# A change to a kernel

A Trainium2 kernel in raw Bass. Each change is traced through the code before it is run; then its result is given, and at the end why.

## The inputs

From the reference program:

~~~python
kernel_name = 'mk_seq_preln_d2_jaxref_r8_cf7c97'
~~~

The reference program's inputs, by name, type and shape:

~~~text
L0_attn_hidden_states: float32 [1, 1024, 512]
L0_attn_in_proj_w: float32 [10304, 512]
L0_attn_conv_weight: float32 [6144, 4]
L0_attn_conv_bias: float32 [6144]
L0_attn_dt_bias: float32 [64]
L0_attn_A_log: float32 [64]
L0_attn_D: float32 [64]
L0_attn_norm_weight: float32 [4096]
L0_attn_out_proj_w: float32 [512, 4096]
L0_ffn_gate_qweight: int32 [64, 1376]
L0_ffn_gate_scales: float32 [4, 1376]
L0_ffn_gate_qzeros: int32 [4, 172]
L0_ffn_gate_g_idx: int32 [512]
L0_ffn_up_qweight: int32 [64, 1376]
L0_ffn_up_scales: float32 [4, 1376]
L0_ffn_up_qzeros: int32 [4, 172]
L0_ffn_up_g_idx: int32 [512]
L0_ffn_down_qweight: int32 [172, 512]
L0_ffn_down_scales: float32 [10, 512]
L0_ffn_down_qzeros: int32 [10, 64]
L0_ffn_down_g_idx: int32 [1376]
L1_attn_Wq: float32 [512, 16, 32]
L1_attn_bq: float32 [16, 32]
L1_attn_Wk: float32 [512, 16, 8]
L1_attn_bk: float32 [16, 8]
L1_attn_Wv: float32 [512, 16, 8]
L1_attn_bv: float32 [16, 8]
L1_ffn_W_base: float32 [512, 512]
L1_ffn_b_base: float32 [512]
L1_ffn_W_router: float32 [8, 512]
L1_ffn_A: float32 [8, 16, 512]
L1_ffn_B: float32 [8, 512, 16]
~~~

## The kernel

This version passes the check below. Parts that the changes do not touch are left out, as marked.

~~~python
from contextlib import ExitStack
import math
import numpy as np
import concourse.bass as bass
from concourse import mybir
F32 = mybir.dt.float32
F32R = mybir.dt.float32r
BF16 = mybir.dt.bfloat16
I32 = mybir.dt.int32
U32 = mybir.dt.uint32
ALU = mybir.AluOpType
ACT = mybir.ActivationFunctionType
AX = mybir.AxisListType
P = 128
L = 1024
D = 512
KT = D // P
HALF = L // 2
NC = L // P
CH = NC // 2
H = 64
HD = 64
G = 8
HG = H // G
GW = HG * HD
NS = 128
TAPS = 4
TILES = GW // P + 2
TB, TC = TILES - 2, TILES - 1
WT = TILES + KT + GW // P
RAW = 4
# ... lines 32 to 40 left out
GU = D // GRP
GD = INTER // GRP
NI = NT * P
# ... lines 44 to 46 left out
NGI = 2 * D // P
NGD = NI // P
# ... lines 49 to 51 left out
def wait(eng, sem, count):
    if isinstance(count, int) and count <= 0:
        return
    eng.wait_ge(sem, count)
# ... lines 56 to 64 left out
        last = pe.matmul(out, lhs(k)[1], rhs(k)[0], start=False, stop=(k == k_tiles - 1))
    return last
def mixer(nc, io, ctx, up, x_res, ident, xn_hi, xn_lo, mean_var2, rstd2, q_prep):
# ... lines 68 to 74 left out
    w_raw = sb("w_raw", [P, RAW, 512])
# ... lines 76 to 81 left out
    norm_w = sb("norm_scale", [P, G, GW // P])
# ... lines 83 to 122 left out
    p_tile, p_gate, p_d0, p_d1 = pb("p_tile"), pb("p_gate"), pb("p_d0"), pb("p_d1")
    p_x, p_in, p_y, p_gb = pb("p_x"), pb("p_in"), pb("p_y"), pb("p_gb")
# ... lines 125 to 129 left out
    s_raw = [sem(f"s_raw{i}") for i in range(RAW)]
# ... lines 131 to 138 left out
    l2_st, l2_var, l2_rs, l2_xn, l2_tr, l2_hi, l2_lo = (
        sem(f"l2_{k}") for k in ("st", "var", "rs", "xn", "tr", "hi", "lo"))
    s_xt, s_gb, s_d, s_prj, s_gate, s_ss, s_out, s_inter, s_intra, s_stn = (
        sem(f"pe_{k}") for k in ("xt", "gb", "d", "prj", "gate", "ss", "out", "inter", "intra", "stn"))
    s_xs, s_e, s_ec, s_cin, s_xc, s_sg, s_zhi, s_sq, s_whi = (
        sem(f"act_{k}") for k in ("xs", "e", "ec", "cin", "xc", "sg", "zhi", "sq", "whi"))
    s_head = sem("ve_head")
    s_gm, s_m, s_tap, s_zlo, s_res, s_t, s_y, s_z, s_stu, s_v, s_wloo = (
        sem(f"ve_{k}") for k in ("gm", "m", "tap", "zlo", "res", "t", "y", "z", "stu", "v", "wloo"))
    s_xdt, s_xw, s_xd, s_std, s_txd, s_rs, s_wlo, s_sum = (
        sem(f"pool_{k}") for k in ("xdt", "xw", "xd", "std", "txd", "rs", "wlo", "sum"))
    MADE_IN = [(0, 1), (2, 3), (4,), (5,)]
    TAPPED = [TAPS, 2 * (TAPS - 1)]
    def tapped(g, hf, j):
        return (g * 2 + hf) * TILES * TAPPED[0] + (g * TILES + hf * j) * (TAPPED[1] - TAPPED[0]) + j * TAPPED[0]
    def hi_of(w):
        return wc_hi[:, w, :] if w < TILES else wr_hi[:, w - TILES, :]
    def lo_of(w):
        return wc_lo[:, w, :] if w < TILES else wr_lo[:, w - TILES, :]
    def k_part(a, k):
        return a[:, k * P:(k + 1) * P]
    ROWS_IN = {4: (0, 1), 5: (2, 3), 6: (4,), 7: (5,)}
    p_row = [p_tile, p_d1, p_tile, p_d1, p_tile, p_tile, p_d1, p_y]
    def rows_in(last, c):
        return ROWS_IN.get(c, ()) if last else ()
# ... lines 164 to 170 stand in the diff
        return (p_tile, p_gate)[j in (1, 3)]
# ... lines 172 to 181 stand in the diff
        if w < 0:
            g, w = g - 1, w + WT
        if w in VE_LO:
# ... lines 185 to 193 stand in the diff
        return w_raw[:, w % RAW, :]
    def raw_ready(eng, g, w):
        if is_zero(g) and TILES <= w < TILES + KT:
            eng.wait_ge(s_graw, 16 * KT)
        else:
            loads = g * len(range(w % RAW, WT, RAW)) + w // RAW + (1 if is_zero(g) and w < TILES else 0)
            eng.wait_ge(s_raw[w % RAW], 16 * loads)
    def half_cols(hf):
        return slice(hf * HALF, (hf + 1) * HALF)
    def conv_tiles(g, last, c):
        def made(c):
# ... lines 205 to 207 left out
            return [(half * TILES + j, g + c // CH, j, 1 - c // CH) for j in MADE_IN[c % CH]]
        return (made(c - 1)[1:] if c % CH else []), made(c)[:1], made(c)[1:]
    def heads(k, c):
        return head_g[:, k, c, :].unsqueeze(2).broadcast_to([P, HG, HD])
    def gate_tile(g, last, c):
        if c < CH:
            return g, c, 1
        return None if last else (g + 1, c - CH, 0)
    def by_tile(ap):
        return ap.rearrange("p (j t) -> p j t", j=GW // P)
    def by_col(ap):
        return ap.unsqueeze(2).broadcast_to([P, GW // P, P])
# ... lines 220 to 239 left out
    def sync(sp):
# ... lines 241 to 248 left out
        sp.dma_start(norm_w[:], io["norm_w"]).then_inc(s_const, 16)
# ... lines 250 to 255 left out
        def load_w(g, w):
# ... lines 257 to 260 left out
            split, count = lo_count(g, before)
            wait(sp, split, at(sp, count))
            sp.dma_start(w_raw[:, w % RAW, :], w_rows[bass.ds(row, P), :]).then_inc(s_raw[w % RAW], 16)
# ... lines 264 to 276 left out
        for j in range(KT):
            sp.dma_start(raw_of(0, TILES + j), w_rows[(TILES + j) * P:(TILES + j + 1) * P, :]).then_inc(s_graw, 16)
# ... lines 279 to 315 left out
            sp.dma_start(q_prep["gi_d"], q_index_f[:, NGI:]).then_inc(s_q_out, 16)
        def tables():
            sp.wait_ge(s_q_out, 16 * (2 * PART + 4))
# ... lines 319 to 325 stand in the diff
            for w in range(TILES + KT, WT):
                load_w(g, w)
        out_weights(0)
# ... lines 329 to 334 left out
    def gpsimd(pool):
        def small_operands():
# ... lines 337 to 339 left out
            pool.tensor_tensor(q_rest, q_raw, q_parts[0], ALU.subtract).then_inc(s_q_op, 1)
# ... lines 341 to 343 left out
            pool.tensor_tensor(q_rest, q_rest, q_parts[1], ALU.subtract).then_inc(s_q_op, 1)
            pool.wait_ge(s_q_op, 4)
            pool.tensor_copy(q_parts[2], q_rest).then_inc(s_q_op, 1)
        def group(g, last):
# ... lines 348 to 354 stand in the diff
                    pool.tensor_tensor(by_head(state_dec[:]), by_head(state[:]), heads(ETOT, c), ALU.mult)\
# ... lines 356 to 361 stand in the diff
                if c < NC - 1:
                    wait(pool, s_stn, st)
                    pool.tensor_tensor(by_head(x_w[:]), by_head(xs[:]), heads(DTW, c), ALU.mult)\
                        .then_inc(s_xw, 1)
                wait(pool, s_intra, n)
                pool.tensor_tensor(by_head(x_dt[:]), by_head(xs[:]), heads(DT, c), ALU.mult)\
                    .then_inc(s_xdt, 1)
                wait(pool, s_y, n)
                pool.tensor_tensor(by_tile(x_d[:]), xbc[:, 0:GW // P, c * P:(c + 1) * P], by_col(d_g[:]), ALU.mult)\
                    .then_inc(s_xd, 1)
                splits = () if last else SPLIT_IN.get(c, ())
                for w in splits:
                    if w in POOL_LO:
# ... lines 375 to 390 stand in the diff
                    up.zeros(pool)
        def sum_squares(m):
            pool.wait_ge(s_sq, m + 1)
            pool.tensor_tensor(squares[:, 0:2 * P], squares[:, 0:2 * P], squares[:, 2 * P:4 * P], ALU.add)\
                .then_inc(s_sum, 1)
            pool.wait_ge(s_sum, 2 * m + 1)
            pool.tensor_tensor(squares[:, 0:P], squares[:, 0:P], squares[:, P:2 * P], ALU.add).then_inc(s_sum, 1)
        def rstd_of(k):
            pool.wait_ge(l2_var, 2 * (k + 1))
            pool.tensor_tensor(rstd2[:, k:k + 1], rstd2[:, k:k + 1], m_half[:], ALU.pow).then_inc(l2_rs, 1)
        def norm(m, slot):
            pool.wait_ge(s_v, m + 1)
            pool.tensor_tensor(g_rstd[:, slot:slot + 1], ssv[:, slot:slot + 1], m_half[:], ALU.pow).then_inc(s_rs, 1)
        def w_rest(g, w):
# ... lines 405 to 425 stand in the diff
        with pool.Fori(1, G - 1) as g:
            group(g, False)
        group(G - 1, True)
        rstd_of(NC - 2)
        sum_squares(LAST)
        up.rest(pool, 0, 0, 0)
        norm(LAST, (NC - 1) % 2)
        up.rest(pool, 0, 1, 1)
        rstd_of(NC - 1)
    def scalar(act):
        def w_round(g, w):
            raw_ready(act, g, w)
            if w < TILES + KT:
                act.activation(hi_of(w), raw_of(g, w), ACT.Copy).then_inc(s_whi, 1)
            else:
                k = w - TILES - KT
                act.activation(hi_of(w), w_raw[:, w % RAW, :], ACT.Copy, scale=norm_w[:, bass.ds(g, 1), k])\
                    .then_inc(s_whi, 1)
        def tile_in(T, g, j, bank=None):
# ... lines 445 to 447 left out
            act.activation(conv[:, j % 2, :], p[:], ACT.Identity, bias=conv_w[:, bass.ds(g, 1), j, TAPS],
                           scale=conv_w[:, bass.ds(g, 1), j, TAPS - 1]).then_inc(s_cin, 1)
        def tile_silu(T, g, j, hf):
            act.wait_ge(s_tap, tapped(g, hf, j) + TAPPED[hf])
            act.activation(xbc[:, j, half_cols(hf)], conv[:, j % 2, :], ACT.Silu).then_inc(s_xc, 1)
        def z_round(m, p):
            act.wait_ge(s_z, m + 1)
            wait(act, s_out, m)
# ... lines 456 to 460 left out
        def gate_silu(T, j, hf, p=p_gate):
            act.wait_ge(s_gate, T + 1)
            act.activation(gate[hf][:, j, :], p[:], ACT.Silu).then_inc(s_sg, 1)
        def group(g, last):
            for c in range(NC):
                n = g * NC + c
                left, now, later = conv_tiles(g, last, c)
# ... lines 468 to 473 left out
                for k, p in enumerate((p_d0, p_d1)):
                    act.activation(em[:, c % 2, k * 512:(k + 1) * 512], p[:], ACT.Exp).then_inc(s_e, 1)
                if c > 0:
                    act.activation(e_cum[:], p_in[:], ACT.Exp).then_inc(s_ec, 1)
                for k in rows_in(last, c):
                    row_round(k)
                for T, tg, j, _ in now:
                    tile_in(T, tg, j)
                for w in splits:
# ... lines 483 to 502 stand in the diff
            act.activation(xn_hi[:, :, c * P:(c + 1) * P], (p_x, p_in)[c % 2][:].rearrange("p (k t) -> p k t", k=KT),
# ... lines 504 to 510 stand in the diff
        act.activation(t_e, t_v, ACT.Abs).then_inc(dt_ac, 1)
        act.wait_ge(dt_ac, 1)
        act.activation(t_e, t_e, ACT.Exp, scale=-1.0).then_inc(dt_ac, 1)
# ... lines 514 to 517 left out
        act.activation(t_rem, t_r, ACT.Exp, scale=-1.0).then_inc(dt_ac, 1)
        tile_in(0, 0, 0, p_tile)
        tile_in(1, 0, 1, p_d1)
        gate_silu(0, 0, 0)
        gate_silu(1, 1, 0, p_in)
        act.wait_ge(dt_tp, 3)
        act.activation(by_half(dtw_t), transposed(p_gb), ACT.Exp).then_inc(dt_ac, 1)
        act.activation(by_half(etot_t), transposed(p_d0), ACT.Exp).then_inc(dt_ac, 1)
        for j in range(TILES):
            tile_silu(j, 0, j, 0)
            if j == 0:
                gate_silu(2, 2, 0, p_x)
            if j + 2 < TILES:
                tile_in(j + 2, 0, j + 2, (p_tile, p_d1)[j % 2])
        gate_silu(3, 3, 0)
# ... lines 533 to 536 left out
        up.round_w(act, 0, 0, 0)
        row_round(NC - 2)
        up.round_w(act, 0, 1, 1)
        row_round(NC - 1)
    def vector(ve):
        def tile_taps(T, g, j, hf, steps, bank=None):
            p = bank_of(j) if bank is None else bank
            s = j % 2
            base = tapped(g, hf, j)
            for k in steps:
                if k == 0:
                    ve.wait_ge(s_cin, T + 1)
                wait(ve, s_tap, base + k)
                if k < TAPS - 1:
                    tap = TAPS - 2 - k
                    sh = TAPS - 1 - tap
                    ve.scalar_tensor_tensor(out=conv[:, s, sh:], in0=p[:, 0:HALF - sh],
                                            scalar=conv_w[:, bass.ds(g, 1), j, tap],
                                            in1=conv[:, s, sh:], op0=ALU.mult, op1=ALU.add).then_inc(s_tap, 1)
                elif hf == 0:
                    ve.tensor_copy(halo[:, j, :], p[:, HALF - TAPS + 1:]).then_inc(s_tap, 1)
                else:
                    tap = k - TAPS + 1
                    sh = TAPS - 1 - tap
                    ve.scalar_tensor_tensor(out=conv[:, s, 0:sh], in0=halo[:, j, tap:],
                                            scalar=conv_w[:, bass.ds(g, 1), j, tap],
                                            in1=conv[:, s, 0:sh], op0=ALU.mult, op1=ALU.add).then_inc(s_tap, 1)
        def variance(m, slot, ss):
            ve.wait_ge(s_ss, m + 1)
            wait(ve, s_rs, m - 1)
            ve.tensor_scalar(ssv[:, slot:slot + 1], ss, 1.0 / GW, EPS, ALU.mult, ALU.add)\
                .then_inc(s_v, 1)
        def z_rest(m, p):
# ... lines 570 to 576 stand in the diff
            ve.scalar_tensor_tensor(out=x_res[:, c, :], in0=p[:], scalar=g_rstd[:, c % 2:c % 2 + 1],
                                    in1=x_res[:, c, :], op0=ALU.mult, op1=ALU.add).then_inc(s_res, 1)
        def w_rest(g, w):
            ve.wait_ge(s_whi, hi_count(g, w))
            raw, hi, lo = w_raw[:, w % RAW, :], hi_of(w).bitcast(F32), lo_of(w)
            if w < TILES + KT:
                ve.tensor_tensor(lo, raw, hi, ALU.subtract).then_inc(s_wloo, 1)
            else:
                ve.scalar_tensor_tensor(out=lo, in0=raw, scalar=norm_w[:, bass.ds(g, 1), w - TILES - KT],
                                        in1=hi, op0=ALU.mult, op1=ALU.subtract).then_inc(s_wloo, 1)
        def row_stats(k):
            ve.wait_ge(s_res, (G - 1) * NC + k + 1)
            ve.bn_stats(stats[:, k, :], x_res[:, k, :]).then_inc(l2_st, 1)
            ve.wait_ge(l2_st, k + 1)
            ve.bn_aggr(mean_var2[:, k, :], stats[:, k, :]).then_inc(l2_var, 1)
            ve.wait_ge(l2_var, 2 * k + 1)
            ve.tensor_scalar(rstd2[:, k:k + 1], mean_var2[:, k, 1:2], EPS, None, ALU.add).then_inc(l2_var, 1)
        def row_norm(k):
            ve.wait_ge(l2_rs, k + 1)
            wait(ve, l2_tr, k - 1)
            ve.tensor_scalar(up.rows[:, k % 2, :], x_res[:, k, :], mean_var2[:, k, 0:1], rstd2[:, k:k + 1],
                             ALU.subtract, ALU.mult).then_inc(l2_xn, 1)
        def row_rest(k):
            ve.wait_ge(l2_hi, k + 1)
            ve.tensor_tensor(xn_lo[:, :, k * P:(k + 1) * P], p_row[k][:].rearrange("p (k t) -> p k t", k=KT),
                             xn_hi[:, :, k * P:(k + 1) * P].bitcast(F32), ALU.subtract).then_inc(l2_lo, 1)
        def zero_bits():
            words, one_in_pack = (a.rearrange("p (n i) -> p n i", i=PACK) for a in (q_zero, q_zero4))
            ve.wait_ge(s_q_in, 16 * 4)
            ve.tensor_tensor(one_in_pack, words, q_shift.unsqueeze(1).broadcast_to([P, (NSC + NSD) // PACK, PACK]),
# ... lines 607 to 611 left out
        def group_index():
            index = ((slice(0, NGI), GU), (slice(NGI, NGI + NGD), GD))
            for cols, groups in index:
                ve.tensor_scalar(q_index_f[:, cols], q_index[:, cols], 0.0, float(groups), ALU.is_lt, ALU.mult)\
# ... lines 616 to 619 left out
            for cols, groups in index:
                ve.tensor_scalar(q_index_f[:, cols], q_index_f[:, cols], 0.0, float(groups - 1), ALU.max, ALU.min)\
                    .then_inc(s_q_i, 1)
        def group(g, last):
            wait(ve, s_xd, g * NC)
            for k, a in enumerate((dt_t, dtw_t, etot_t)):
                ve.tensor_scalar(head_g[:, k, :, :], a[:, :, bass.ds(g * HG, HG)], 1.0, None, ALU.mult)\
                    .then_inc(s_head, 1)
            ve.tensor_scalar(d_g[:], d_b[:, bass.ds(g * (GW // P), GW // P)], 1.0, None, ALU.mult).then_inc(s_head, 1)
            for c in range(NC):
                n = g * NC + c
                st = g * (NC - 1) + c
                first = isinstance(g, int) and n == 0
                left, now, later = conv_tiles(g, last, c)
                tail = last and c >= CH
                ve.wait_ge(s_gb, n + 1)
                wait(ve, s_m, 2 * n)
# ... lines 637 to 645 stand in the diff
                for k in range(2):
                    ve.wait_ge(s_e, 2 * n + k + 1)
                    m = em[:, c % 2, k * 512:(k + 1) * 512].rearrange("p (h t) -> p h t", h=HG // 2)
                    ve.tensor_tensor(m, m, gm.unsqueeze(1).broadcast_to([P, HG // 2, P]), ALU.mult)\
# ... lines 650 to 658 stand in the diff
                    wait(ve, s_z, n)
                    ve.tensor_tensor(y[:], p_in[:], e_cum[:], ALU.mult).then_inc(s_t, 1)
                if c < NC - 1:
                    ve.wait_ge(s_stn, st + 1)
                    wait(ve, s_stu, st)
                    if c > 0:
                        ve.wait_ge(s_std, g * (NC - 2) + c)
                        ve.tensor_tensor(state[:], p_x[:], state_dec[:], ALU.add).then_inc(s_stu, 1)
# ... lines 667 to 676 stand in the diff
                    ve.wait_ge(s_txd, st)
                    ve.tensor_tensor(y[:], y[:], p[:], ALU.add).then_inc(s_y, 1)
                else:
                    ve.wait_ge(s_xd, n + 1)
                    wait(ve, s_sq, n)
                    wait(ve, s_z, n)
                    ve.tensor_tensor(y[:], x_d[:], p[:], ALU.add).then_inc(s_y, 1)
                ve.wait_ge(s_y, n + 1)
# ... lines 685 to 697 stand in the diff
                    group_index()
                if last and 0 < c < CH:
                    row_stats(c - 1)
                if last and c == NC - 2:
# ... lines 702 to 713 stand in the diff
                             xn_hi[:, :, c * P:(c + 1) * P].bitcast(F32), ALU.subtract).then_inc(ln_lo, 1)
        for c in range(NC + 3):
            if c < NC:
                ve.wait_ge(s_x[c], 16)
                ve.bn_stats(stats[:, c, :], x_res[:, c, :]).then_inc(ln_st, 1)
            if 2 <= c < NC + 2:
                ve.wait_ge(ln_rs, c)
                wait(ve, ln_tr, c - 3)
                ve.tensor_scalar(xnt[:, c % 2, :], x_res[:, c - 2, :], mean_var[:, c - 2, 0:1],
                                 rstd[:, c - 2:c - 1], ALU.subtract, ALU.mult).then_inc(ln_xn, 1)
# ... lines 724 to 733 left out
            if c == CH + 1:
                ve.tensor_copy(hi_of(WT - 1), w_dt[:]).then_inc(dt_ve, 1)
                ve.memset(t_mask, 1.0).then_inc(dt_ve, 1)
                ve.wait_ge(dt_ve, 2)
                ve.tensor_tensor(lo_of(WT - 1), w_dt[:], hi_of(WT - 1).bitcast(F32), ALU.subtract)\
                    .then_inc(s_split_dt, 1)
                ve.memset(t_mask[:, 0:HALF:P], 0.0).then_inc(s_split_dt, 1)
        for a in range(2):
            rows = slice(a * H, (a + 1) * H)
            ve.wait_ge(dt_mm, a + 1)
            ve.tensor_scalar(t_v[rows], (p_d0, p_d1)[a][rows, :], head_c[rows, 0:1], None, ALU.add)\
# ... lines 745 to 751 left out
        ve.tensor_tensor(t_dt, t_e, t_dt, ALU.subtract).then_inc(dt_ve, 1)
        ve.wait_ge(dt_ve, 8)
        ve.wait_ge(dt_ac, 5)
        ve.tensor_tensor(t_dt, t_dt, t_rem, ALU.mult).then_inc(s_split_dt, 1)
        ve.wait_ge(s_split_dt, 3)
        ve.tensor_tensor(t_dt, t_dt, t_r, ALU.add).then_inc(dt_ve, 1)
        ve.tensor_scalar(head_c[:, 2:3], head_c[:, 3:4], -1.0, None, ALU.mult).then_inc(dt_ve, 1)
# ... lines 759 to 761 left out
        ve.tensor_scalar(t_a, t_dt, head_c[:, 2:3], LOG_FLOOR, ALU.mult, ALU.max).then_inc(ln_st, 1)
        ve.wait_ge(ln_st, NC + 2)
        ve.wait_ge(s_split_dt, 2)
        ve.tensor_tensor_scan(t_cum, t_mask, t_a, 0.0, ALU.mult, ALU.add).then_inc(ln_st, 1)
        ve.wait_ge(ln_st, NC + 3)
        cum_c = t_cum.rearrange("p (c t) -> p c t", t=P)
        ve.tensor_tensor(t_rem.rearrange("p (c t) -> p c t", t=P), cum_c[:, :, P - 1:P].broadcast_to([P, CH, P]),
                         cum_c, ALU.subtract).then_inc(dt_ve, 1)
        ve.tensor_copy(t_parts[0], t_cum).then_inc(dt_ve, 1)
        ve.wait_ge(dt_ve, 12)
        ve.tensor_tensor(t_r, t_cum, t_parts[0], ALU.subtract).then_inc(ln_st, 1)
# ... lines 773 to 775 left out
        ve.tensor_tensor(t_parts[2], t_r, t_parts[1], ALU.subtract).then_inc(dt_ve, 1)
# ... lines 777 to 783 left out
        ve.tensor_tensor(dtw_t[:], dtw_t[:], dt_t[:], ALU.mult).then_inc(dt_ve, 1)
# ... lines 785 to 798 left out
    def tensor(pe):
        def conv_tile(T, g, j, hf, bank=None, made=0):
            if bank is not None:
                wait(pe, s_tap, TAPS * (j - 1))
            elif j in (1, 2, 4):
                wait(pe, s_sg, made)
            else:
                wait(pe, s_tap, tapped(g, hf, {3: 2}.get(j, j)))
            if hf == 0:
                pe.wait_ge(s_whi, hi_count(g, j))
                pe.wait_ge(*lo_count(g, j))
# ... lines 810 to 812 left out
        def gate_product(g, j, hf, p=p_gate):
            if hf == 0:
                pe.wait_ge(s_whi, hi_count(g, TILES + j))
                pe.wait_ge(*lo_count(g, TILES + j))
            three_pass(pe, p[:], lambda k: (k_part(hi_of(TILES + j), k), k_part(lo_of(TILES + j), k)),
                       lambda k: (xn_hi[:, k, half_cols(hf)], xn_lo[:, k, half_cols(hf)]), KT).then_inc(s_gate, 1)
        def next_gate(g, last, n, c):
            tile = gate_tile(g, last, c)
            if tile:
                tg, j, hf = tile
                if c % CH < 2:
                    pe.wait_ge(s_tap, tapped(tg, hf, 2 * j) + TAPPED[hf])
                elif c % CH == 2:
                    pe.wait_ge(s_tap, tapped(tg, hf, 4))
                else:
                    pe.wait_ge(s_sg, CH + n)
                gate_product(*tile, gate_bank(c))
        def sum_rows(m, ss):
            pe.wait_ge(s_sum, 2 * (m + 1))
            pe.matmul(ss, squares[:, 0:P], ones[:], start=True, stop=True).then_inc(s_ss, 1)
        def row_transpose(k, n):
            pe.wait_ge(l2_xn, k + 1)
            pe.wait_ge(s_tap, tapped(G - 1, 1, TILES - 1) + TAPPED[1])
            if p_row[k] is p_d1:
                pe.wait_ge(s_e, 2 * (n + 1))
                if k == NC - 2:
                    up.scaled(pe)
            elif p_row[k] is p_tile:
                wait(pe, l2_lo, {2: 1, 4: 3, 5: 5}.get(k, 0))
            for j in range(KT):
                mm = pe.transpose(k_part(p_row[k][:], j), up.rows[:, k % 2, j * P:(j + 1) * P], ident[:])
            mm.then_inc(l2_tr, 1)
        def out_product(m, p):
            wait(pe, s_res, m)
            pe.wait_ge(s_zhi, m + 1)
            three_pass(pe, p[:], lambda k: (zt_hi[:, k, :], zt_lo[:, k, :]),
                       lambda k: (hi_of(TILES + KT + k), lo_of(TILES + KT + k)), GW // P,
                       lambda: pe.wait_ge(s_zlo, m + 1)).then_inc(s_out, 1)
        def group(g, last):
            for c in range(NC):
                n = g * NC + c
                first = isinstance(g, int) and n == 0
                tail = last and c >= CH
                left, now, later = conv_tiles(g, last, c)
                cs = slice(c * P, (c + 1) * P)
                if c % CH == 0:
                    pe.wait_ge(s_xc, (2 * g + c // CH + 1) * TILES - 2)
                if c > 0:
                    pe.wait_ge(s_stu, g * (NC - 1) + c)
                elif first:
                    pe.wait_ge(s_sg, CH - 1)
                else:
                    pe.wait_ge(s_xs, n)
                for j in range(GW // P):
# ... lines 867 to 873 stand in the diff
                pe.matmul(p_gb[:, 0:P], xbc[:, TB, cs], xbc[:, TC, cs], start=True, stop=True).then_inc(s_gb, 1)
                pe.wait_ge(s_dl[c % 2], 32 * (g * (NC // 2) + c // 2 + 1))
                if c > 0:
                    wait(pe, s_t, g * (NC - 1) + c - 1)
                    for j in range(GW // P):
# ... lines 879 to 885 stand in the diff
                    pe.wait_ge(l2_lo, k + 1)
                for k, p in enumerate((p_d0, p_d1)):
                    mm = pe.matmul(p[:], d_lhs[:, c % 2, :], d_rhs[:, c % 2, k * 512:(k + 1) * 512],
                                   start=True, stop=True)
# ... lines 890 to 902 stand in the diff
                    pe.wait_ge(s_stu, g * (NC - 1) + c)
                    pe.wait_ge(s_ec, g * (NC - 1) + c)
                    for j in range(GW // P):
# ... lines 906 to 908 left out
                if c < NC - 1:
                    pe.wait_ge(s_gm, 2 * (n + 1))
                    pe.wait_ge(s_xw, g * (NC - 1) + c + 1)
                    pe.wait_ge(s_xs, n + 1)
# ... lines 913 to 928 stand in the diff
                else:
                    wait(pe, s_zlo, n)
                for h in range(HG):
                    a, j = h % 2 * HD, h // 2
# ... lines 933 to 938 stand in the diff
            pe.wait_ge(ln_xn, c + 1)
            wait(pe, ln_lo, c - 1)
            for k in range(KT):
# ... lines 942 to 944 left out
        for a in range(2):
            pe.wait_ge(ln_lo, CH * (a + 1))
            three_pass(pe, (p_d0, p_d1)[a][:],
                       lambda k: (k_part(hi_of(WT - 1), k), k_part(lo_of(WT - 1), k)),
# ... lines 949 to 951 left out
        conv_tile(1, 0, 1, 0, p_d1)
# ... lines 953 to 955 left out
        for src, dst in ((t_dt, p_y), (t_rem, p_gb), (None, p_d0)):
            for b in range(CH):
                rows_c = src[:, b * P:(b + 1) * P] if src is not None \
                    else t_cum[:, (b + 1) * P - 1:(b + 1) * P].broadcast_to([P, P])
# ... lines 960 to 962 left out
        for j in range(2, TILES):
            conv_tile(j, 0, j, 0, (p_tile, p_d1)[j % 2])
        pe.wait_ge(s_sg, 1)
        gate_product(0, 3, 0)
        pe.wait_ge(dt_ve, 15)
        group(0, False)
        with pe.Fori(1, G - 1) as g:
            group(g, False)
# ... lines 971 to 978 stand in the diff
        row_transpose(NC - 2, LAST)
        up.product(pe, 0, 0, 0)
        up.product(pe, 0, 1, 0)
        row_transpose(NC - 1, LAST)
        pe.wait_ge(l2_lo, NC - 1)
        up.spread_down(pe)
        pe.wait_ge(l2_lo, NC)
        up.product(pe, 0, 0, 1)
    up.banks = (p_d0, p_tile), (p_d1, p_gate), (p_x, p_gb), (p_in, p_y)
    up.free = ((s_res, LAST + 1), (s_zlo, LAST + 1), (s_m, 2 * (LAST + 1)))
    return sync, gpsimd, scalar, vector, tensor
def swiglu_up(nc, io, ctx, up, at_place, xn_hi, xn_lo, h_hi, h_ring, h_rows, h_put, wd_hi, wd_lo, q_prep, early):
# ... lines 991 to 999 left out
    up.rows = h_lo[:].bitcast(F32)
    shift = sb("q_shift", [P, 1], I32)
    sc_gu = sb("sc_gu_parts", [PART * GU, 2 * NI], BF16)
    sc_d = sb("sc_d_parts", [P, D], BF16)
    zp_gu = sb("zp_gu", [GU, 2 * NI], BF16)
    zp_d = sb("zp_d", [P, D], BF16)
    hot_gu = sb("hot_gu", [PART * GU, 2 * D], BF16)
# ... lines 1007 to 1035 left out
    def load_q(sp, t, m):
        row = at(sp, (3 * t + m) * P)
        wait(sp, s_wz, 3 * t + m - 2)
        sp.dma_start(q[:, m, :], q_rows[bass.ds(row, P), :]).then_inc(s_q[m], 16)
    def tables(sp):
        index = {k: q_prep[k].rearrange("p n -> (p n)").unsqueeze(0) for k in ("gi_gu", "gi_d")}
        sp.dma_start(row_of[:], io["row_of"]).then_inc(f_gu, 16)
        sp.dma_start(gi_gu, index["gi_gu"].broadcast_to([PART * GU, 2 * D])).then_inc(f_gu, 16)
# ... lines 1044 to 1050 left out
        sp.dma_start(gi_d0, index["gi_d"][:, 0:L].broadcast_to([PART * GD, L])).then_inc(f_d, 16)
        sp.dma_start(gi_d1, index["gi_d"][:, L:NI].broadcast_to([PART * GD, NI - L])).then_inc(f_d, 16)
        sp.wait_ge(f_zero, 3)
        sp.dma_start(sc_d[0:PART * GD, :], q_prep["sc_d"].rearrange("k p n -> (k p n)")
                     .rearrange("(r n) -> r n", n=D)).then_inc(f_scales_d, 16)
# ... lines 1056 to 1058 left out
    def sync(sp):
# ... lines 1060 to 1067 left out
        for done, count in up.free:
            sp.wait_ge(done, count)
# ... lines 1070 to 1083 left out
    def rest(pool, t, m, slot):
        pool.wait_ge(s_hi, 3 * t + m + 1)
        pool.tensor_tensor(w_lo[:, m, :], wf[:, slot, :], w_hi[:, m, :].bitcast(F32), ALU.subtract).then_inc(s_lo, 1)
# ... lines 1087 to 1143 left out
    def scale(ve, t, m, slot):
# ... lines 1145 to 1151 left out
        ve.tensor_tensor(wf[:, slot, :], q[:, m, :], p_z[slot][:], ALU.subtract).then_inc(s_wz, 1)
        ve.wait_ge(s_wz, u + 1)
        ve.tensor_tensor(wf[:, slot, :], wf[:, slot, :], p_s[slot][:], ALU.mult).then_inc(s_wf, 1)
# ... lines 1155 to 1157 left out
    def one_hot(ve, index, hot, col):
        ve.tensor_scalar(hot, index, row_of[0:hot.shape[0], col:col + 1], None, ALU.is_equal).then_inc(f_hot, 1)
# ... lines 1160 to 1167 left out
    def vector(ve):
        def down_rest(t, slot):
            ve.wait_ge(s_hi, 3 * t + 3)
            ve.tensor_tensor(wd_lo[:, bass.ds(t, 1), :].rearrange("p a n -> p (a n)"), wf[:, slot, :],
                             dest(wd_hi, w_hi, t, 2).bitcast(F32), ALU.subtract).then_inc(s_lod, 1)
        def inner(t, hf):
            ve.wait_ge(s_u, 2 * t + hf + 1)
            ve.wait_ge(s_ga, 2 * t + hf + 1)
            ve.tensor_tensor(g_act[:, hf, :], p_u[hf][:], g_act[:, hf, :], ALU.mult).then_inc(s_h, 1)
# ... lines 1177 to 1186 left out
    def spread(pe, t, m, slot):
        u = 3 * t + m
        wait(pe, s_wf, u - 1)
        if isinstance(u, int) and u == 0:
            pe.wait_ge(f_hot, 1)
            pe.wait_ge(f_scales, 32)
        if m == 2:
            rows_t = bass.ds(t * P, P)
            pe.matmul(p_z[slot][:], hot_d[:, rows_t], zp_d[:], start=True, stop=True)
            pe.matmul(p_s[slot][:], hot_d[:, rows_t], sc_d[:], start=True, stop=True).then_inc(s_dq, 1)
            return
        cols = bass.ds(m * NI + t * P, P)
        words = zp_gu[:, cols]
        for k in range(KT):
            r = slice(m * D + k * P, m * D + (k + 1) * P)
            pe.matmul(p_z[slot][:, k * P:(k + 1) * P], hot_gu[0:GU, r], words, start=True, stop=True)
        for k in range(KT):
            r = slice(m * D + k * P, m * D + (k + 1) * P)
            mm = pe.matmul(p_s[slot][:, k * P:(k + 1) * P], hot_gu[:, r], sc_gu[:, cols], start=True, stop=True)
        mm.then_inc(s_dq, 1)
# ... lines 1207 to 1210 left out
    def product(pe, t, m, hf):
        p, done = ((p_g, s_g), (p_u, s_u))[m]
# ... lines 1213 to 1215 left out
        three_pass(pe, p[hf][:],
                   lambda k: (w_hi[:, m, k * P:(k + 1) * P], w_lo[:, m, k * P:(k + 1) * P]),
                   lambda k: (xn_hi[:, k, half_of(hf)], xn_lo[:, k, half_of(hf)]), KT,
                   (lambda: pe.wait_ge(s_lo, 2 * t + m + 1)) if hf == 0 else None).then_inc(done, 1)
    def tensor(pe):
        def tile(t, odd):
            first = isinstance(t, int) and t == 0
# ... lines 1223 to 1235 left out
    up.tables, up.zeros, up.rest, up.round_w, up.unpack, up.scale = tables, zeros, rest, round_w, unpack, scale
    up.hot_gu = hot_of_gu
    up.scaled = lambda pe: pe.wait_ge(s_wf, 1)
    up.hot_down, up.spread, up.spread_down, up.product = hot_of_down, spread, spread_down, product
# ... lines 1240 to 1252 left out
def token_tiles(nc, io, ctx, x_res, h_hi, h_ring, h_rows, h_put, wd_hi, wd_lo, ident, prod, wkv_raw, w_in):
# ... lines 1254 to 1331 left out
    def pipeline(step, first=0):
# ... lines 1333 to 1338 left out
    def _(sp):
        for hf in range(2):
            sp.wait_ge(h_put[hf], 16 * NT)
        sp.dma_start(bq_raw, io["bq"].broadcast_to([2, DH * HQ])).then_inc(w_in[2], 16)
        sp.dma_start(b_raw[:, QW:QKV], io["bkv"].broadcast_to([2, 2 * KVW])).then_inc(w_in[2], 16)
        sp.dma_start(expert[:], io["expert"].broadcast_to([P, E])).then_inc(w_in[2], 16)
        sp.dma_start(b_raw[:, QKV:], io["b_base"].broadcast_to([2, D])).then_inc(w_in[2], 16)
# ... lines 1346 to 1353 left out
        def step(i):
            if 0 < i < NC - 1:
                load_h(i + 1)
            if live(i - 3):
                sp.wait_ge(v_fin, i - 2)
                sp.dma_start(io["out"][bass.ds((i - 3) * P, P), :], out_t[:]).then_inc(s_store, 16)
# ... lines 1360 to 1362 left out
    def _(pool):
        pool.memset(m_half[:], -0.5).then_inc(c_pool, 1)
        pool.memset(zero[:], 0.0).then_inc(c_pool, 1)
        def w_rest(n):
            hi, lo, raw = weights()[n]
            pool.wait_ge(w_hi_s, n + 1)
            pool.tensor_tensor(lo, raw, hi.bitcast(F32), ALU.subtract).then_inc(w_lo_s, 1)
        w_rest(0)
        w_rest(1)
        def step(i):
# ... lines 1373 to 1384 left out
            if i < NC:
# ... lines 1386 to 1389 left out
                pool.tensor_tensor(shift2[:, 0:1], mv2[:, 0:1], rs2[:, 1:2], ALU.mult).then_inc(g_rs2, 1)
                pool.wait_ge(g_rs2, 3 * i + 2)
                pool.tensor_tensor(shift2[:, 1:2], zero[:], shift2[:, 0:1], ALU.subtract).then_inc(g_rs2, 1)
# ... lines 1393 to 1402 left out
    def _(act):
        for n, (hi, lo, raw) in enumerate(weights()):
# ... lines 1405 to 1412 left out
            act.activation(hi, raw, ACT.Copy).then_inc(w_hi_s, 1)
        def step(i):
# ... lines 1415 to 1443 left out
            if live(c):
                act.wait_ge(v_rt, 7 * c + 1)
                act.activation(rt[:, 0:1], m8[:, 0:1], ACT.Exp, scale=-1.0, bias=m8[:, 1:2]).then_inc(a_rt, 1)
            if live(b):
                act.wait_ge(v_den, 4 * b + 3)
                act.activation(flat(s[:]), flat(s[:]), ACT.Exp, scale=1.0 / float(np.sqrt(DH))).then_inc(a_exp, 1)
        pipeline(step)
    @block.vector
    def _(ve):
# ... lines 1453 to 1456 left out
        ve.tensor_scalar(ones[:], ident[0:2, :], 0.0, 1.0, ALU.mult, ALU.add).then_inc(w_bias, 1)
# ... lines 1458 to 1460 left out
        ve.tensor_tensor(b_rest, b_raw, b_two[:].bitcast(F32), ALU.subtract).then_inc(w_bias, 1)
        ve.wait_ge(w_bias, 4)
        ve.tensor_scalar(b_rest, b_rest, ident[0:2, 1:2], None, ALU.mult).then_inc(w_bias, 1)
        ve.wait_ge(w_bias, 5)
        ve.scalar_tensor_tensor(out=b_two[:], in0=b_two[:].bitcast(F32), scalar=ident[0:2, 0:1], in1=b_rest,
                                op0=ALU.mult, op1=ALU.add).then_inc(w_bias, 1)
        def layer_stats(x, st, mv, rs, count, c):
            ve.bn_stats(st[:], x).then_inc(count, 1)
            ve.wait_ge(count, 3 * c + 1)
            ve.bn_aggr(mv[:], st[:]).then_inc(count, 1)
            ve.wait_ge(count, 3 * c + 2)
            ve.tensor_scalar(rs[:, 0:1], mv[:, 1:2], EPS, None, ALU.add).then_inc(count, 1)
        def step(i):
# ... lines 1474 to 1485 left out
            if live(d):
                ve.wait_ge(a_hw, d + 1)
                ve.tensor_tensor(hw_lo[:], p_t4[:, 0:P], hw_hi[:].bitcast(F32), ALU.subtract).then_inc(v_lo4, 1)
            if live(c):
                ve.wait_ge(v_att, 3 * (c + 1))
                ve.tensor_tensor(o[:], o[:], den[:].unsqueeze(2).broadcast_to([P, DH, HK]), ALU.mult).then_inc(v_x3, 1)
                ve.wait_ge(v_x3, 2 * c + 1)
                x = x_tile(c).rearrange("p (n r) -> p n r", r=REP)
                ve.tensor_tensor(x, x, flat(o[:]).unsqueeze(2).broadcast_to([P, QW, REP]), ALU.add).then_inc(v_x3, 1)
# ... lines 1495 to 1499 left out
            if live(c):
                ve.wait_ge(g_rs3, c + 1)
                wait(ve, s_t3, c)
                ve.tensor_scalar(rows3[:], x_tile(c), mv3[:, 0:1], rs3[:, 1:2], ALU.subtract, ALU.mult).then_inc(v_n3, 1)
# ... lines 1504 to 1506 left out
            if live(c):
                ve.wait_ge(a_n3, c + 1)
                ve.tensor_tensor(flat(n3_lo[:]), p_t3[:], flat(n3_hi[:]).bitcast(F32), ALU.subtract).then_inc(v_lo3, 1)
# ... lines 1510 to 1534 left out
            if live(c):
# ... lines 1536 to 1539 left out
                ve.tensor_scalar(w8b[:], expert[:], sel[:, 1:2], rt[:, 0:1], ALU.is_equal, ALU.mult).then_inc(v_rt, 1)
# ... lines 1541 to 1544 left out
                ve.tensor_scalar(w8b[:], w8[:], rt[:, 2:3], LORA_SCALE, ALU.mult, ALU.mult).then_inc(v_hw, 1)
                ve.wait_ge(v_hw, 2 * c + 1)
                ve.tensor_tensor(hw[:].rearrange("p (e r) -> p e r", e=E), p_r[:, 0:ER].rearrange("p (e r) -> p e r", e=E),
                                 w8b[:].unsqueeze(2).broadcast_to([P, E, RANK]), ALU.mult).then_inc(v_hw, 1)
        step(0)
        hi, lo, raw = weights()[-1]
        ve.wait_ge(w_hi_s, len(weights()))
        ve.tensor_tensor(lo, raw, hi.bitcast(F32), ALU.subtract).then_inc(w_lo_b, 1)
# ... lines 1553 to 1628 left out
def program(nc, io):
    with ExitStack() as outer:
# ... lines 1631 to 1636 left out
        q_prep = {k: nc.dram_tensor(f"q_{k}", shape, dt, kind="Internal").ap() for k, shape, dt in (
            ("sc_gu", [PART, P, NSC], BF16), ("sc_d", [PART, P, NSD], BF16), ("zp_gu", [P, NSC], BF16),
            ("zp_d", [P, NSD], BF16), ("gi_gu", [P, NGI], F32), ("gi_d", [P, NGD], F32))}
        with ExitStack() as held:
# ... lines 1641 to 1643 left out
            with ExitStack() as ctx:
# ... lines 1645 to 1652 left out
                up = Stage()
                mix = mixer(nc, io, ctx, up, x_res, ident, xn_hi, xn_lo, mean_var, rstd, q_prep)
                later = [up_end]
# ... lines 1656 to 1692 left out
def layouts(v):
# ... lines 1694 to 1745 left out
    index = [np.concatenate([f["L0_ffn_gate_g_idx"], f["L0_ffn_up_g_idx"]]), pad(f["L0_ffn_down_g_idx"], NI, 0)]
# ... lines 1747 to 1776 left out
~~~

## The check

Each version is built for the chip and then run in the instruction-level simulator with its race detector on. The run must end, and the outputs must be finite and agree with the reference within bounds. A version can fail by a data race, a semaphore race, a deadlock, NaN or inf, wrong values, a read of memory that it has not written, or a refusal by the build. The simulator fills memory that was never written with NaN and refuses most reads of bytes that still belong to an earlier tile.

## Change 1, to the kernel above

~~~diff
--- before.py
+++ after.py
@@ -164,7 +164,9 @@
     def y_bank(last, c):
         return p_x if last and c == NC - 1 else p_y
     def ss_bank(last, c):
-        return p_gate[:, 0:1] if last and CH <= c < NC else p_gb[:, 3 * P:3 * P + 1]
+        return (p_gb if last and c >= CH else p_d1)[:, 3 * P:3 * P + 1]
+    def out_bank(last, c):
+        return p_gate if last and c >= CH else p_d0
     def gate_bank(c):
         return p_tile if c % CH < 2 else p_gate
     def bank_of(j):
@@ -172,10 +174,9 @@
     SPLIT_IN = {1: (0, 1), 2: (2, 3), 3: (4,), 4: (5, 6), 5: (7,), 6: (8,), 7: (9,)}
     LAST = NC * G - 1
     OUT = TILES + KT
-    VE_LO = [OUT, OUT + 1]
-    POOL_LO = list(range(OUT)) + ["scaled", OUT + 2, "scaled", OUT + 3]
-    FIRST = [0, 1, 2, 3, 6, 7, 8, 9, 4, 5] + POOL_LO[OUT:]
-    ROUNDED = [OUT + 2, OUT + 3, OUT, OUT + 1]
+    VE_LO = list(range(OUT, WT))
+    POOL_LO = list(range(OUT))
+    FIRST = [0, 1, 2, 3, 6, 7, 8, 9, 4, 5]
     def is_zero(g):
         return isinstance(g, int) and g == 0
     def lo_count(g, w):
@@ -185,9 +186,7 @@
             return s_wloo, g * len(VE_LO) + VE_LO.index(w) + 1
         return s_wlo, g * len(POOL_LO) + (FIRST if is_zero(g) else POOL_LO).index(w) + 1
     def hi_count(g, w):
-        if w >= OUT:
-            return g * WT + OUT + ROUNDED.index(w) + 1
-        return g * WT + (FIRST.index(w) if is_zero(g) else w) + 1
+        return g * WT + (FIRST.index(w) if is_zero(g) and w < OUT else w) + 1
     def raw_of(g, w):
         if is_zero(g) and TILES <= w < TILES + KT:
             return gate_second[:, w - TILES, :]
@@ -319,7 +318,7 @@
             sp.wait_ge(s_prj, 2 * G * TILES)
             sp.wait_ge(s_xc, 2 * G * TILES)
             sp.wait_ge(s_z, (G - 1) * NC + CH)
-            for w in (VE_LO[-1], WT - 1):
+            for w in (WT - 1, TILES - 1):
                 sp.wait_ge(*lo_count(G - 1, w))
             up.tables(sp)
         def out_weights(g):
@@ -348,7 +347,7 @@
             for c in range(NC):
                 n = g * NC + c
                 st = g * (NC - 1) + c
-                if last and c > 1:
+                if last and 1 < c < CH:
                     rstd_of(c - 2)
                 if 0 < c < NC - 1:
                     pool.wait_ge(s_stu, st)
@@ -356,6 +355,8 @@
                         .then_inc(s_std, 1)
                 if not (isinstance(g, int) and n == 0):
                     sum_squares(n - 1)
+                if last and c >= CH:
+                    rstd_of(c - 2)
                 if c == 0:
                     pool.wait_ge(s_head, 4 * (g + 1))
                 pool.wait_ge(s_xs, n + 1)
@@ -375,16 +376,13 @@
                         w_rest(g + 1, w)
                 if last and c == CH - 1:
                     small_operands()
-                if c == 0:
-                    for w in (OUT + 2, OUT + 3):
-                        out_rest(g, w)
-                if last and c >= CH:
+                if not (isinstance(g, int) and n == 0) and not (last and c >= CH):
                     norm(n - 1, (c - 1) % 2)
                 if c > 0:
                     pool.wait_ge(s_t, st)
                     pool.wait_ge(s_xd, n + 1)
                     pool.tensor_tensor(y[:], y[:], x_d[:], ALU.add).then_inc(s_txd, 1)
-                if not (isinstance(g, int) and n == 0) and not (last and c >= CH):
+                if last and c >= CH:
                     norm(n - 1, (c - 1) % 2)
                 if last and c == CH + 1:
                     pool.wait_ge(s_z, (G - 1) * NC + CH)
@@ -405,21 +403,13 @@
             pool.wait_ge(s_whi, hi_count(g, w))
             pool.tensor_tensor(lo_of(w), raw_of(g, w), hi_of(w).bitcast(F32), ALU.subtract)\
                 .then_inc(s_wlo, 1)
-        def out_rest(g, w):
-            raw = w_raw[:, w % RAW, :]
-            scale = norm_w[:, bass.ds(g, 1), w - OUT].broadcast_to([P, D])
-            pool.wait_ge(s_whi, hi_count(g, w))
-            pool.tensor_tensor(raw, raw, scale, ALU.mult).then_inc(s_wlo, 1)
-            done, count = lo_count(g, w)
-            pool.wait_ge(done, count - 1)
-            pool.tensor_tensor(lo_of(w), raw, hi_of(w).bitcast(F32), ALU.subtract).then_inc(s_wlo, 1)
         pool.memset(ones[:], 1.0)
         pool.memset(m_half[:], -0.5).then_inc(ln_rs, 1)
         pool.wait_ge(ln_rs, 1)
         for c in range(NC):
             pool.wait_ge(ln_var, 2 * (c + 1))
             pool.tensor_tensor(rstd[:, c:c + 1], rstd[:, c:c + 1], m_half[:], ALU.pow).then_inc(ln_rs, 1)
-        for w in FIRST[:OUT]:
+        for w in FIRST:
             w_rest(0, w)
         pool.wait_ge(s_parts, 16 * PART * 2)
         group(0, False)
@@ -483,20 +473,24 @@
                     w_round(g + 1, w)
                 if c % CH == 0:
                     wait(act, s_xd, n)
+                if c == 0:
+                    wait(act, s_out, n)
+                    for w in range(OUT, WT):
+                        w_round(g, w)
                 for tile in left + now:
                     tile_silu(*tile)
                 for T, tg, j, _ in later:
                     tile_in(T, tg, j)
+                made = gate_tile(g, last, c)
                 if c == 0:
-                    wait(act, s_out, n)
-                    for w in ROUNDED:
-                        w_round(g, w)
+                    gate_silu(CH + n, made[1], made[2], gate_bank(c))
                 act.wait_ge(s_y, n + 1)
                 wait(act, s_ss, n)
                 act.activation(squares[:], y[:], ACT.Square).then_inc(s_sq, 1)
+                if made and 0 < c % CH < 2 or made and c == CH:
+                    gate_silu(CH + n, made[1], made[2], gate_bank(c))
                 z_round(n, y_bank(last, c))
-                made = gate_tile(g, last, c)
-                if made:
+                if made and c % CH >= 2:
                     gate_silu(CH + n, made[1], made[2], gate_bank(c))
         for c in range(NC):
             act.wait_ge(ln_tr, c + 1)
@@ -504,7 +498,7 @@
                            ACT.Copy).then_inc(ln_hi, 1)
             if c >= CH:
                 w_round(0, c - CH)
-        for w in FIRST[CH:OUT]:
+        for w in FIRST[CH:]:
             w_round(0, w)
         act.wait_ge(s_const, 16 * 6)
         act.wait_ge(dt_ve, 4)
@@ -570,7 +564,7 @@
             ve.wait_ge(s_zhi, m + 1)
             ve.tensor_tensor(zt_lo[:].rearrange("p k t -> p (k t)"), p[:],
                              zt_hi[:].rearrange("p k t -> p (k t)").bitcast(F32), ALU.subtract).then_inc(s_zlo, 1)
-        def residual(m, c, p=p_d0):
+        def residual(m, c, p):
             ve.wait_ge(s_out, m + 1)
             ve.wait_ge(s_rs, m + 1)
             wait(ve, s_res, m)
@@ -637,9 +631,7 @@
                 ve.tensor_tensor(gm, p_gb[:, 0:P], tri[:], ALU.mult).then_inc(s_gm, 1)
                 ve.tensor_copy(b_tok[:], p_gb[:, P:2 * P]).then_inc(s_gm, 1)
                 for tile in left:
-                    tile_taps(*tile, range(1 if c == 1 else 2, TAPPED[tile[3]]))
-                if tail:
-                    variance(n - 1, (c - 1) % 2, ss_bank(last, c))
+                    tile_taps(*tile, range(3, TAPPED[tile[3]]))
                 for k in rows_in(last, c):
                     row_norm(k)
                 ve.wait_ge(s_gm, 2 * (n + 1))
@@ -650,9 +642,8 @@
                         .then_inc(s_m, 1)
                 for tile in now:
                     tile_taps(*tile, range(TAPPED[tile[3]]))
-                if tail:
-                    residual(n - 1, c - 1)
-                    row_stats(c - 1)
+                if not first and not tail:
+                    variance(n - 1, (c - 1) % 2, ss_bank(last, c))
                 if c > 0:
                     ve.wait_ge(s_inter, st)
                     wait(ve, s_sq, n)
@@ -667,10 +658,15 @@
                     else:
                         wait(ve, s_inter, st)
                         ve.tensor_copy(state[:], p_x[:]).then_inc(s_stu, 1)
+                if c == 0:
+                    for w in VE_LO:
+                        w_rest(g, w)
+                if not first and not tail:
+                    residual(n - 1, (c - 1) % NC, out_bank(last, c))
+                for k in rows_in(last, c):
+                    row_rest(k)
                 for tile in later:
                     tile_taps(*tile, range(1))
-                if not first and not tail:
-                    variance(n - 1, (c - 1) % 2, ss_bank(last, c))
                 p = y_bank(last, c)
                 ve.wait_ge(s_intra, n + 1)
                 if c > 0:
@@ -685,13 +681,16 @@
                 ve.wait_ge(s_sg, g * NC + (CH if c < CH else NC))
                 ve.tensor_tensor(by_tile(p[:]), by_tile(y[:]), gate[c // CH][:, :, c % CH * P:(c % CH + 1) * P], ALU.mult)\
                     .then_inc(s_z, 1)
-                if not first and not tail:
-                    residual(n - 1, (c - 1) % NC)
-                for k in rows_in(last, c):
-                    row_rest(k)
+                for tile in later:
+                    tile_taps(*tile, range(1, 3))
+                if tail:
+                    variance(n - 1, (c - 1) % 2, ss_bank(last, c))
                 if last and c == NC - 1:
                     up.scale(ve, 0, 0, 0)
                 z_rest(n, p)
+                if tail:
+                    residual(n - 1, c - 1, out_bank(last, c))
+                    row_stats(c - 1)
                 if last and c == 2:
                     zero_bits()
                 if last and c == CH - 1:
@@ -702,12 +701,6 @@
                     up.hot_gu(ve)
                     up.unpack(ve, 0, 0)
                     up.unpack(ve, 0, 1)
-                if c == 0:
-                    for w in VE_LO:
-                        w_rest(g, w)
-                else:
-                    for tile in later:
-                        tile_taps(*tile, range(1, 2))
         def ln_rest(c):
             ve.wait_ge(ln_hi, c + 1)
             ve.tensor_tensor(xn_lo[:, :, c * P:(c + 1) * P], (p_x, p_in)[c % 2][:].rearrange("p (k t) -> p k t", k=KT),
@@ -867,7 +860,8 @@
                     mm = pe.transpose(p_x[:, j * P:(j + 1) * P], xbc[:, j, cs], ident[:])
                 mm.then_inc(s_xt, 1)
                 wait(pe, s_m, 2 * n)
-                wait(pe, s_v, n - 1)
+                if tail:
+                    pe.wait_ge(s_v, n - 1)
                 if c % CH == 0:
                     pe.wait_ge(s_xc, (2 * g + c // CH + 1) * TILES)
                 pe.transpose(p_gb[:, P:2 * P], xbc[:, TB, cs], ident[:])
@@ -879,7 +873,8 @@
                         pe.matmul(p_in[:, j * P:(j + 1) * P], head_rows[:, j, :], d_lhs[:, c % 2, :],
                                   start=True, stop=True)
                 wait(pe, s_e, 2 * n)
-                wait(pe, s_res, n - 1)
+                wait(pe, s_res, n - 2 if tail and c > CH else n - 1)
+                wait(pe, s_v, n - 1)
                 if first:
                     pe.wait_ge(s_tap, TILES * TAPS)
                 for k in rows_in(last, c - 1):
@@ -890,13 +885,14 @@
                 mm.then_inc(s_d, 1)
                 for tile in now:
                     conv_tile(*tile, made=CH + n)
-                if tail:
-                    pe.wait_ge(s_sg, LAST + 1)
-                    wait(pe, s_v, n - 1)
+                if c == 1:
+                    pe.wait_ge(s_whi, (g + 1) * WT)
+                    pe.wait_ge(*lo_count(g, WT - 1))
+                if not first and not tail:
+                    pe.wait_ge(s_e, 2 * n + 1)
+                    out_product(n - 1, out_bank(last, c))
+                    pe.wait_ge(s_e, 2 * (n + 1))
                     sum_rows(n - 1, ss_bank(last, c))
-                if not first and not later:
-                    pe.wait_ge(s_e, 2 * n + 1)
-                    out_product(n - 1, p_d0)
                 for k in rows_in(last, c):
                     row_transpose(k, n)
                 if c > 0:
@@ -913,16 +909,7 @@
                     pe.matmul(p_x[:], b_tok[:], x_w[:], start=True, stop=True).then_inc(s_stn, 1)
                 for tile in later:
                     conv_tile(*tile, made=CH + n)
-                if c == 1:
-                    pe.wait_ge(s_whi, (g + 1) * WT)
-                    for w in (VE_LO[-1], WT - 1):
-                        pe.wait_ge(*lo_count(g, w))
-                if not first and later:
-                    pe.wait_ge(s_e, 2 * n + 1)
-                    out_product(n - 1, p_d0)
                 pe.wait_ge(s_m, 2 * (n + 1))
-                if not first and not tail:
-                    sum_rows(n - 1, ss_bank(last, c))
                 pe.wait_ge(s_xdt, n + 1)
                 if last and c == NC - 1:
                     pe.wait_ge(s_xs, n + 1)
@@ -933,6 +920,10 @@
                     mm = pe.matmul(y_bank(last, c)[a:a + HD, j * P:(j + 1) * P], x_dt[:, h * HD:(h + 1) * HD],
                                    em[:, c % 2, h * P:(h + 1) * P], start=True, stop=True)
                 mm.then_inc(s_intra, 1)
+                if tail:
+                    sum_rows(n - 1, ss_bank(last, c))
+                    pe.wait_ge(s_sg, LAST + 1)
+                    out_product(n - 1, out_bank(last, c))
                 next_gate(g, last, n, c)
         pe.wait_ge(s_ident, 16)
         for c in range(NC):
@@ -971,8 +962,8 @@
         group(G - 1, True)
         pe.wait_ge(s_res, LAST)
         up.spread(pe, 0, 0, 0)
+        pe.wait_ge(l2_lo, NC - 2)
         pe.wait_ge(s_v, LAST)
-        pe.wait_ge(l2_lo, NC - 2)
         up.spread(pe, 0, 1, 1)
         sum_rows(LAST, ss_bank(True, NC))
         out_product(LAST, p_y)
~~~

### Trace

1. The hunks in diff order.
- `ss_bank`/`out_bank`/`residual(m, c, p)`: non-tail sums go to p_d1 column 384 and tail sums to p_gb column 384; out products go to p_d0 non-tail and p_gate in the tail.
- `VE_LO`, `POOL_LO`, `FIRST`, `hi_count`: all four out-weight remainders are now on Vector (s_wloo) and the rounding order becomes 10..13 (s_whi).
- Sync: `tables` waits on weights 13 and 5.
- Pool: in the tail, `rstd_of` follows `sum_squares`. `norm` precedes the y add in non-tail chunks and follows it in the tail. `out_rest` is removed.
- Scalar: out rounding is earlier at c=0, and `gate_silu` is earlier for c%4 in (0,1).
- Vector: variance, residual, w_rest, row_rest and the later taps move; in the tail, variance and residual come after the z product.
- PE: out_product and sum_rows move ahead of the state work in non-tail chunks and behind intra in the tail; waits on s_v and s_res change. After the groups, the l2_lo and s_v waits swap.

2. Weight counts. TILES=6, KT=4, OUT=10, WT=14. Scalar rounds FIRST (10 weights), then at c=0 of group 0 weights 10..13, so s_whi reaches 14; `hi_count(0,13)` = 14. Group 1 splits then run 0..9 in order, giving 14+w+1. Vector increments s_wloo once per out weight, so `lo_count(g,13)` = 4g+4. PE at c=1 waits for 14(g+1) and 4(g+1), both produced at c=0. Counts agree.

3. Are the out weights overwritten while PE reads group g-1? Scalar does `wait(act, s_out, n)` before the rounds at c=0, and `out_product(n-1)` is what raises s_out to n. Vector's `w_rest` waits s_whi, which follows. Closed. The operand `norm_w[:, bass.ds(g, 1), k]` is a [P,1] scalar, legal for Vector. For `tables`, s_wloo = 32 implies that raw 10..13 of the last group were loaded. The exact slot rule of `load_w` is left out.

4. Non-tail banks. Middle chunk n=20: PE writes p_d0 with out_product(19) after `s_e >= 41` (exp has read p_d0), then p_d1 column 384 after `s_e >= 42`. At n=21 the D matmuls wait s_res >= 20 (residual(19)) and s_v >= 20 (variance(19)). Both readers are finished. Closed by these two waits.

5. Taps. A later tile now gets k=0 before y, k=1,2 after the z product, and 3 up to TAPPED in the next chunk. For hf=0 that is 0,1,2,3; for hf=1 it is 0..5. `conv_tile(3)` waits for tile 1 complete, and the p_gate gate product at c%4==2 waits `tapped(tg, hf, 4)`. No step is missed.

6. Early `gate_silu` at c=0. It writes gate[1][:,0,:], last read by Vector in chunk n-1. Scalar waited s_z >= n in z_round(n-1). Its PSUM input comes from `next_gate` after intra(n), which needs s_m, s_xdt and the tile-0 taps. None of these needs square(n). No cycle.

7. Non-tail cycle test at c=0, n=8. Vector variance(7) needs s_ss 8; PE sum_rows(7) needs s_sum 16, from Pool's `sum_squares(7)` at the head of the chunk. Residual(7) needs s_rs 8; Pool's norm(7) now precedes its `s_t` wait. Scalar rounds need s_out 8, which does not depend on this Vector chunk beyond earlier work. Closed.

8. Tail at c=4, n=60. PE runs intra(60), sum_rows(59) into p_gb, waits s_sg >= 64, then out_product(59) into p_gate. The last gate silu has T = 4+59 = 63, so s_sg = 64. Vector does y, z, variance(59), z_rest(60), residual(59). z_round(60) needs s_out 60, which PE delivers without residual(59) (it needs s_res 59, residual(58), done at c=3). Pool's norm(59) follows its y add, and s_v 60 is available. The next p_gb write at n=61 waits s_v >= 60. Closed. Row order: row_stats(3) at c=4 feeds rstd_of(3) at Pool c=5, then row_norm(3) at c=5, consistent.

9. Last chunk, c=7, n=LAST=63. Vector code after the z product:
`variance(n - 1, ...)`, then
`if last and c == NC - 1: up.scale(ve, 0, 0, 0)`, then
`z_rest(n, p)`, then
`if tail: residual(n - 1, c - 1, ...)`.
So `up.scale` now stands before residual(62). Before the change the residual came earlier, just after the em products. Can scale run first?
Scale reads `p_z[slot]` and `p_s[slot]`. Unit (0,0) is written there by `up.spread(pe, 0, 0, 0)`, whose last matmul has `mm.then_inc(s_dq, 1)`. PE issues it after `group(G - 1, True)` and after
`pe.wait_ge(s_res, LAST)`, that is s_res >= 63.
s_res rises only in `residual`, by one per call: residual(m) makes it m+1. The value 63 therefore comes from residual(62), the call placed behind `up.scale` on the Vector queue.

10. Is there another way around the cycle? After c=6, residual(61) leaves s_res = 62. PE in c=7 runs out_product(62), whose `wait(pe, s_res, m)` asks 62, so PE passes it, ends the group (no next gate) and stops at s_res >= 63. Vector stops inside scale for the spread result, and ScalarE/VectorE queues are strict FIFO by the Trainium skill's TensorE page, so residual(62) cannot overtake. Scale's opening lines, 1145 to 1151, are left out, so its wait on s_dq is not printed. It is required because scale reads the banks that spread fills, and nothing else printed could order that read. `up.scaled`, which waits s_wf >= 1 before row 6 reuses p_d1, shows that scale consumes this spread result.

11. Remaining places. z_rest(63), the final residual and row_stats(6) sit behind the same Vector stall; Pool's rstd_of(6) then waits for l2_var. The swap of the l2_lo and s_v waits is harmless alone. The final sum_rows(LAST) still uses p_gb, since c=NC is >= CH.

12. Weighing. The counts, banks and rotations in steps 2 to 8 hold. The one fault is the cycle in the last chunk: Vector scale needs PE spread, spread needs s_res 63, and s_res 63 needs the residual queued behind scale. It does not depend on timing. The only reserve is the hidden head of scale; without a wait there, scale would read the banks before spread fills them. The forecast is a hang at the end of the mixer.

Verdict before the run: it deadlocks (chance of passing: 3 in 100).

### Result

The version deadlocked.

~~~text
DeadlockException: Deadlock detected!
simulate(): machine quiescent with 25 timeline(s) still parked — deadlock:
  core 0 I-1228: parked on SemWait { wait: SyncWait { sync_type: semaphore, id: 143, ant_name: Some("l2_var"), wait_mode: sem_ge_imm, wait_value: Some(14), wait_reg: None }, receive_overhead_ns: 35 }
  core 0 I-2417: parked on SemWait { wait: SyncWait { sync_type: semaphore, id: 203, ant_name: Some("f_ve_wf"), wait_mode: sem_ge_imm, wait_value: Some(1), wait_reg: None }, receive_overhead_ns: 8 }
[cut]
~~~

## Trying a fix

Step 9 found it: `up.scale` queued ahead of residual(62). Pool's `rstd_of(NC - 2)` is parked on l2_var 14, from row_stats(6) behind that residual; f_ve_wf 1 is likely `s_wf`, which scale would raise. Scale must follow the residual that spread's s_res 63 needs.

~~~diff
--- before.py
+++ after.py
@@ -686,10 +686,10 @@
                 if tail:
                     variance(n - 1, (c - 1) % 2, ss_bank(last, c))
-                if last and c == NC - 1:
-                    up.scale(ve, 0, 0, 0)
                 z_rest(n, p)
                 if tail:
                     residual(n - 1, c - 1, out_bank(last, c))
                     row_stats(c - 1)
+                if last and c == NC - 1:
+                    up.scale(ve, 0, 0, 0)
                 if last and c == 2:
                     zero_bits()
~~~

z_rest(63) needs out_product(62), which needs only s_res 62. residual(62) then raises s_res to 63, PE can issue spread, and scale follows; row_stats(6) brings l2_var to 14. No count, bank or size changes, and scale only moves later on its queue. The risk is a race or a second wait cycle after the groups, partly in left-out Vector lines, that the hang has hidden. Chance of passing: 87 in 100.

The patched version passed the check.

The run bears out that moving `up.scale` cures the wait cycle; it was not run on a chip. The patch gives up issuing scale ahead of `z_rest(63)`, residual(62) and row_stats(6). The forecast's "needs only s_res 62" leaves out the other waits of out_product(62): `s_sg` 64, `s_zhi` 63 and `s_zlo` 63. The tie of f_ve_wf to `s_wf` and the safety of the left-out Vector lines were guesses; no race showed.

## Why change 1 failed

The deciding rule is the code's wait cycle together with the Trainium skill's strict FIFO for VectorE: a call queued behind a blocked one cannot raise the count that would free it. Before the change, `residual(n - 1, c - 1)` stood ahead of scale, so the same PE wait for `s_res` was met. A chip would hang too.

The trace in hindsight. The forecast was right. Steps 9 and 10 decided it, and the patched version passed with only the order of these calls changed.

Step 3 has one misquote: "The operand `norm_w[:, bass.ds(g, 1), k]`" is Scalar's scale; Vector's is `norm_w[:, bass.ds(g, 1), w - TILES - KT]`. The conclusion stands.

Step 7 places norm(7) before an `s_t` wait, but at c = 0 Pool has no such wait, since it stands under `if c > 0:`. The step's conclusion does not need it.

Step 10 rested on scale's left-out head. The hang agrees with a wait there, so the early read that step 12 named as the alternative did not occur. The slot rule of `load_w` in step 3 stays unprinted; the patched version passed with it as it is.

To carry over. When a call on one in-order queue is moved behind a call that waits for another engine, check whether that other engine's producer first waits on a semaphore raised by the moved call, and run the last trip with numbers.
